# A change to a kernel

A Trainium2 kernel in raw Bass. Each change is traced through the code before it is run; then its result is given, and at the end why.

## The inputs

From the reference program:

~~~python
kernel_name = 'mk_conv_seq_d4_conv_nchw256_r4_36d872'
~~~

The reference program's inputs, by name, type and shape:

~~~text
x: float32 [4, 64, 16, 16]
L0_conv_Wq: float32 [32, 64]
L0_conv_bq: float32 [32]
L0_conv_Wk: float32 [32, 64]
L0_conv_bk: float32 [32]
L0_conv_Wv: float32 [64, 64]
L0_conv_bv: float32 [64]
L1_conv_Wf: float32 [8, 64]
L1_conv_bf: float32 [8]
L1_conv_Wg: float32 [8, 64]
L1_conv_bg: float32 [8]
L1_conv_Wh: float32 [64, 64]
L1_conv_bh: float32 [64]
L1_conv_gamma: float32 [1]
L2_conv_Wq: float32 [64, 64]
L2_conv_Wk: float32 [64, 64]
L2_conv_Wv: float32 [64, 64]
L2_conv_gamma: float32 [1]
L3_conv_gn_w: float32 [64]
L3_conv_gn_b: float32 [64]
L3_conv_qkv_w: float32 [192, 64]
L3_conv_qkv_b: float32 [192]
L3_conv_proj_w: float32 [64, 64]
L3_conv_proj_b: float32 [64]
L3_conv_gproj_w: float32 [64, 64]
L3_conv_gproj_b: float32 [64]
~~~

## The kernel

This version passes the check below. Parts that the changes do not touch are left out, as marked.

~~~python
from contextlib import ExitStack
import numpy as np
import concourse.bass as bass
from concourse import mybir
B, C, N = 4, 64, 256
PAIRS = 2
P = 128
HALF = N // 2
HID0 = 32
HID1 = 8
HEADS, HD = 8, 8
GROUP = 2
KINDS3 = 3
Q_LOW = (2, 3)
K_LOW = (1, 3)
QUAD = 32
MAXROW = KINDS3 * HD
HPG = P // QUAD
EPS = 1e-5
VALUES0 = 4
GROUPS = [
    [("w0", P), ("cols", 16)],
# ... lines 23 to 27 left out
COLS = ["b0", "b1", "bv0", "gamma1", "gamma2", "bq3", "bk3", "ones_rows",
        "gn_w", "gn_b", "proj_b", "gproj_b", "minus_ones_rows", "bv3"]
def places():
    at, where, spans = 0, {}, []
    for group in GROUPS:
        first = at
        for name, width in group:
            where[name] = (at, width)
            at += width
        spans.append((first, at))
    return where, spans, at
def conv_attention_chain(nc: bass.Bass, x: bass.AP, pack: bass.AP, out: bass.AP):
    f32, f32r = mybir.dt.float32, mybir.dt.float32r
    ALU, ACT, AX = mybir.AluOpType, mybir.ActivationFunctionType, mybir.AxisListType
# ... lines 42 to 44 left out
    R = range(PAIRS)
    UNITS = 4 * PAIRS
    with ExitStack() as ctx:
        def sb(name, shape, dt=f32):
            return ctx.enter_context(nc.sbuf_tensor(name, shape, dt))
        def pair_sb(name, shape, dt=f32):
            return [sb(f"{name}{p}", shape, dt) for p in R]
        def pair_sem(name):
            return [ctx.enter_context(nc.semaphore(f"{name}{p}")) for p in R]
        W = sb("W", [P, width])
        def w(name):
            a, n = where[name]
            return W[:, a:a + n]
        def col(name):
            a = where["cols"][0] + COLS.index(name)
            return W[:, a:a + 1]
        ident = w("ident")
        ident_r = sb("ident_r", [P, P], f32r)
        idle = sb("idle", [P, N], f32r)
        one_rows = sb("one_rows", [P, P])
        feature_bias = sb("feature_bias", [P, 2])
        X = pair_sb("X", [P, N])
# ... lines 67 to 69 left out
        V = pair_sb("V", [P, 2, P])
        VS = pair_sb("VS", [P, 2, P])
        NM = [[sb(f"NM{p}{b}", [P, 2]) for b in range(2)] for p in R]
        SUM = pair_sb("SUM", [P, 2, 2])
        RS = pair_sb("RS", [P, 2, 2])
        RB = pair_sb("RB", [P, N])
        ATT = pair_sb("ATT", [P, N])
        E = [[sb(f"E{p}{b}", [P, 2, N]) for b in range(2)] for p in R]
        ET = [[sb(f"ET{p}{b}", [P, 2, N]) for b in range(2)] for p in R]
        ST6 = pair_sb("ST6", [P, 6])
        MV = pair_sb("MV", [P, 2])
        GM = pair_sb("GM", [P, 9])
        half_pow = sb("half_pow", [P, 1])
        XN = pair_sb("XN", [P, N])
        QH, QL = pair_sb("QH", [P, N], f32r), pair_sb("QL", [P, N], f32r)
        KH, KL = pair_sb("KH", [P, N], f32r), pair_sb("KL", [P, N], f32r)
        sel = {k: sb(f"sel_{k}", [P, 2, HEADS, QUAD], f32r) for k in ("qh", "ql", "kh", "kl")}
        QKS = [sb(f"QKS{i}", [P, 2, N], f32r) for i in range(4)]
        QSA = [sb(f"QSA{i}", [P, N], f32r) for i in range(2)]
        NM3 = [sb(f"NM3{i}", [P, 2, HPG]) for i in range(2)]
        AUGW = [sb(f"AUGW{i}", [P, 2, P], f32r) for i in range(2)]
        E3 = [sb(f"E3{i}", [P, HPG, 2, N]) for i in range(3)]
        VA = pair_sb("VA", [P, 2, 2, HEADS, QUAD])
        OS = [sb(f"OS{i}", [P, 2, N]) for i in range(2)]
        R3 = [sb(f"R3{i}", [P, 4, HPG]) for i in range(2)]
        ON = pair_sb("ON", [P, 2, 2, C])
        OT = pair_sb("OT", [P, N])
        Y = pair_sb("Y", [P, N])
        PS = [ctx.enter_context(nc.psum_tensor(f"PS{p}", [P, 2048], f32)) for p in R]
        bank_a = [PS[p][:, 0:512] for p in R]
        bank_b = [PS[p][:, 512:1024] for p in R]
        bank_c = [PS[p][:, 1024:1536] for p in R]
        bank_d = [PS[p][:, 1536:2048] for p in R]
# ... lines 103 to 107 left out
        k3_banks = [bank_b[0][:, 0:N], stack_bank[:, 0:N]]
        q3_banks = [bank_a[0][:, 0:N], stack_bank[:, N:2 * N]]
# ... lines 110 to 113 left out
        w_loaded = [ctx.enter_context(nc.semaphore(f"w_loaded{g}")) for g in range(len(GROUPS))]
        prep_vector = ctx.enter_context(nc.semaphore("prep_vector"))
        ones_set = ctx.enter_context(nc.semaphore("ones_set"))
        idle_set = ctx.enter_context(nc.semaphore("idle_set"))
        prep_pool = ctx.enter_context(nc.semaphore("prep_pool"))
        q_made, k_made, v_made = pair_sem("q_made"), pair_sem("k_made"), pair_sem("v_made")
        q_out, k_out, v_out = pair_sem("q_out"), pair_sem("k_out"), pair_sem("v_out")
        a2_made = ctx.enter_context(nc.semaphore("a2_made"))
        a2_out = ctx.enter_context(nc.semaphore("a2_out"))
# ... lines 123 to 134 left out
        group_mean, rstd, xn_out, gfeat_made = (pair_sem(n) for n in
                                                ("group_mean", "rstd", "xn_out", "gfeat_made"))
        q_high, q_low, k_high, k_low = (pair_sem(n) for n in ("q_high", "q_low", "k_high", "k_low"))
        stacked, stack_out, scores3, maxima3, max_high, max_parts = (
            ctx.enter_context(nc.semaphore(n)) for n in
            ("stacked", "stack_out", "scores3", "maxima3", "max_high", "max_parts"))
        aug_made, aug_out, scores_t, exps3, mixed3 = (
            ctx.enter_context(nc.semaphore(n)) for n in
            ("aug_made", "aug_out", "scores_t", "exps3", "mixed3"))
        o_out, o_out_v, turned3, recips3, on_out = (
            ctx.enter_context(nc.semaphore(n))
            for n in ("o_out", "o_out_v", "turned3", "recips3", "on_out"))
        second_norm = ctx.enter_context(nc.semaphore("second_norm"))
        out_bias_made = ctx.enter_context(nc.semaphore("out_bias_made"))
        back_made, ot_out, proj_made = (
            ctx.enter_context(nc.semaphore(n)) for n in ("back_made", "ot_out", "proj_made"))
        y_out, stored = pair_sem("y_out"), pair_sem("stored")
        def rows_of_maxima(u):
            return AUGW[u % 2][:, :, :].rearrange("q h (j r) -> q h j r", r=QUAD)
        def t_of(u, two):
            return t_late if two == 1 and u >= 6 else t_banks
        def mix_of(u):
            if u == 6:
                return bank_b[0][:, 0:N]
            if u == 7:
                return bank_a[1][:, 0:N]
            return mix_bank[:, 0:N]
        def score_bank(two):
            return (s_low, s_high)[two]
        block = ctx.enter_context(nc.Block())
        @block.sync
        def _(sp):
            for p in R:
                sp.dma_start(X[p][:, :], x_pairs[p]).then_inc(x_loaded[p], 16)
            for g, (a, z) in enumerate(spans):
                if g not in (0, VALUES0):
                    sp.dma_start(W[:, a:z], pack[:, a:z]).then_inc(w_loaded[g], 16)
            for p in R:
                sp.wait_ge(y_out[p], 1)
                sp.dma_start(out_pairs[p], Y[p][:, :]).then_inc(stored[p], 16)
            for p in R:
                sp.wait_ge(stored[p], 16)
        ZEROED = 2 * PAIRS + len(sel) + 1
        PREPARED = ZEROED + PAIRS + 1 + 2 * KINDS3
        @block.gpsimd
        def _(pool):
# ... lines 181 to 188 left out
            for p in R:
                pool.memset(VA[p].rearrange("t h b e r -> t (h b e) r")[:, :, HD:HD + 1], 1.0)\
                    .then_inc(prep_pool, 1)
            pool.wait_ge(w_loaded[1], 16)
            pool.tensor_copy(ident_r[:, :], ident).then_inc(prep_pool, 1)
            fold = ident.rearrange("p (b h d) -> p b h d", b=2, d=HD)
            for side, low in (("q", Q_LOW), ("k", K_LOW)):
                for kind in range(KINDS3):
                    part = side + ("l" if kind in low else "h")
                    pool.tensor_copy(sel[part][:, :, :, kind * HD:(kind + 1) * HD], fold)\
                        .then_inc(prep_pool, 1)
            def group_rstd(p):
                pool.wait_ge(stat[p], (5, 6)[p])
                pool.tensor_tensor(GM[p][:, 3:4], GM[p][:, 2:3], half_pow[:, :], ALU.pow)\
                    .then_inc(rstd[p], 1)
            def parts_of_maxima(u):
                rows, maxima_u = rows_of_maxima(u), NM3[u % 2][:, :, :]
                pool.wait_ge(maxima3, 2 * u + 2)
                if u >= 2:
                    pool.wait_ge(aug_made, u - 1)
                pool.tensor_copy(rows[:, :, :, MAXROW], maxima_u).then_inc(max_high, 1)
                pool.wait_ge(max_high, u + 1)
                pool.tensor_tensor(rows[:, :, :, MAXROW + 1], maxima_u,
                                   rows[:, :, :, MAXROW].bitcast(f32), ALU.subtract)\
                    .then_inc(max_parts, 1)
            def second_factors():
                m = GM[1]
                pool.wait_ge(rstd[1], 1)
                pool.tensor_tensor(m[:, 4:5], m[:, 3:4], col("gn_w"), ALU.mult)\
                    .then_inc(second_norm, 1)
                pool.wait_ge(second_norm, 1)
                pool.tensor_scalar(m[:, 5:6], m[:, 8:9], m[:, 4:5], col("gn_b"), ALU.mult,
                                   ALU.subtract).then_inc(second_norm, 1)
            def second_normalised():
                m = GM[1]
                pool.wait_ge(second_norm, 2)
                pool.tensor_scalar(m[:, 6:7], MV[1][:, 0:1], m[:, 4:5], m[:, 5:6], ALU.mult,
                                   ALU.subtract).then_inc(second_norm, 1)
                pool.tensor_scalar(XN[1][:, :], X[1][:, :], m[:, 4:5], m[:, 5:6], ALU.mult,
                                   ALU.subtract).then_inc(xn_out[1], 1)
            group_rstd(0)
            group_rstd(1)
            second_factors()
            parts_of_maxima(0)
            second_normalised()
            for u in range(1, UNITS):
                parts_of_maxima(u)
        @block.tensor
        def _(pe):
            def keep_clock(n, bank):
                for _ in range(n):
                    pe.matmul(bank[:, 0:N], idle[:, 0:P], idle[:, :], start=True, stop=True)
            def halves(t, rows, half):
                return t[rows, half * HALF:(half + 1) * HALF]
            def values(layer, tokens, p):
                if layer == 0:
                    pe.wait_ge(w_loaded[VALUES0], 16)
                bank = v3_bank if layer == 3 else bank_c[p][:, 0:N]
                if layer == 3 and p == 1:
                    pe.wait_ge(stat[1], 8)
                for half in range(2):
                    mm = pe.matmul(bank[:, half * P:(half + 1) * P],
                                   tokens[:, half * HALF:(half + 1) * HALF], w(f"wv{layer}"),
                                   start=True, stop=True)
                mm.then_inc(v_made[p], 1)
            def values1(p):
                if p == 0:
                    pe.wait_ge(ones_set, 1)
                for half in range(2):
                    to = bank_c[p][:, N + half * P:N + (half + 1) * P]
                    pe.matmul(to, one_rows[:, :], w("vb1"), start=True, stop=False)
                    mm = pe.matmul(to, X[p][:, half * HALF:(half + 1) * HALF], w("wv1"),
                                   start=False, stop=True)
                mm.then_inc(v_made[p], 1)
            def spread_reciprocals(layer, p):
                pe.wait_ge(recips[p], layer + 1)
                if layer == 0 and p == 1:
                    pe.wait_ge(rows_out[0], 1)
                elif layer == 2:
                    pe.wait_ge(rows_out[1 - p], 1 + p)
                for half in range(2):
                    at = p * N + half * HALF
                    for b in range(2):
                        mm = pe.matmul(bank_d[1][b * C:(b + 1) * C, at:at + HALF],
                                       RS[p][:, b, half:half + 1].broadcast_to([P, C]),
                                       ident, start=True, stop=True)
                mm.then_inc(rows_made[p], 1)
            def project(layer, p):
                if layer == 0:
                    pe.wait_ge(x_loaded[p], 16)
                    if p == 0:
                        pe.wait_ge(w_loaded[0], 16)
                else:
                    if p == 0:
                        pe.wait_ge(w_loaded[layer], 16)
                    pe.wait_ge(x_new[p], layer)
                if layer == 2 and p == 0:
                    pe.wait_ge(a2_out, 1)
                lhs = A2[:, :] if layer == 2 else w(f"w{layer}")
                pe.matmul(bank_a[p][:, 0:N], lhs, X[p][:, :], start=True, stop=True)\
                    .then_inc(q_made[p], 1)
            def query_key_product():
                pe.wait_ge(w_loaded[2], 16)
                pe.matmul(bank_d[0][:, 0:P], w("nq2"), w("nk2"), start=True, stop=True)\
                    .then_inc(a2_made, 1)
            def out_bias_product():
                pe.wait_ge(w_loaded[3], 16)
                pe.matmul(bank_d[0][:, P:P + 1], w("wp3"), col("bv3"), start=True,
                          stop=True).then_inc(out_bias_made, 1)
            def score(layer, p):
                pe.wait_ge(q_out[p], layer + 1)
                if layer < 2:
                    pe.wait_ge(k_out[p], layer + 1)
                lhs = Qs[p]
                rhs = X[p] if layer == 2 else K0s[p]
                size = C if layer == 2 else QUAD
                for half in range(2):
                    for b in range(2):
                        rows = slice(b * size, (b + 1) * size)
                        bank = (bank_a, bank_b)[b][p]
                        mm = pe.matmul(bank[:, half * N:(half + 1) * N], halves(lhs, rows, half),
                                       rhs[rows, :], start=True, stop=True)
                        if half == 1:
                            mm.then_inc(scores[p], 1)
            def turn(layer, b, p):
                bank = (bank_a, bank_b)[b][p]
                pe.wait_ge(exps[p], 2 * layer + b + 1)
                if layer == 0 and p == 0 and b == 0:
                    pe.wait_ge(w_loaded[1], 16)
                for m in range(2):
                    for n in range(2):
                        tp = pe.transpose(bank[:, m * N + n * HALF:m * N + (n + 1) * HALF],
                                          E[p][b][:, n, m * HALF:(m + 1) * HALF], ident)
                tp.then_inc(turned[p], 1)
            def mix(layer, p):
                pe.wait_ge(v_out[p], layer + 1)
                if layer != 1:
                    pe.wait_ge(turned_out[p], layer // 2 + 1)
                    pe.wait_ge(turned_out1[p], layer // 2 + 1)
                lhs, rhs = (VS[p], E[p]) if layer == 1 else (V[p], ET[p])
                for m in range(2):
                    for b in range(2):
                        mm = pe.matmul(bank_c[p][b * C:(b + 1) * C, 0:N],
                                       lhs[:, m, b * C:(b + 1) * C], rhs[b][:, m, :],
                                       start=(m == 0), stop=(m == 1))
                mm.then_inc(mixed[p], 1)
            def group_means(p):
                pe.wait_ge(stat[p], 2)
                if p == 1:
                    pe.wait_ge(v_out[0], 4)
                pe.matmul(mean_banks[p][:, 0:2], w("gavg"), MV[p][:, :], start=True, stop=True)\
                    .then_inc(group_mean[p], 1)
            def project3(p):
                if p == 0:
                    pe.wait_ge(w_loaded[3], 16)
                    pe.wait_ge(stat[0], 8)
                else:
                    pe.wait_ge(second_norm, 3)
                    pe.wait_ge(stack_out, 4)
                pe.matmul(mean_banks[p][:, 0:1], w("wg3"), GM[p][:, 6:7], start=True, stop=True)\
                    .then_inc(gfeat_made[p], 1)
                pe.wait_ge(xn_out[p], 1)
                pe.matmul(k3_banks[p], w("wk3"), XN[p][:, :], start=True, stop=True)\
                    .then_inc(k_made[p], 1)
                pe.matmul(q3_banks[p], w("wq3"), XN[p][:, :], start=True, stop=True)\
                    .then_inc(q_made[p], 1)
            def stack(u):
                p, b, g = u // 4, u // 2 % 2, u % 2
                if u == 0:
                    pe.wait_ge(prep_pool, PREPARED)
                else:
                    pe.wait_ge(stack_out, u)
                if u == 4:
                    pe.wait_ge(q_low[1], 1)
                for i, side, hi, lo, high, low in ((1, "k", KH, KL, k_high, k_low),
                                                   (0, "q", QH, QL, q_high, q_low)):
                    if u % 4 == 0:
                        pe.wait_ge(high[p], 1)
                        pe.wait_ge(low[p], 1)
                    for part, t in (("h", hi), ("l", lo)):
                        lhs = sel[side + part][:, b, g * HPG:(g + 1) * HPG, :]
                        mm = pe.matmul(stack_bank[:, i * N:(i + 1) * N],
                                       lhs.rearrange("c h r -> c (h r)"), t[p][:, :],
                                       start=(part == "h"), stop=(part == "l"))
                mm.then_inc(stacked, 1)
            def score3(u, two):
                pe.wait_ge(stack_out, u + 1)
                if u > 0:
                    pe.wait_ge(maxima3, 2 * u - 1 + two)
                elif two == 1:
                    pe.wait_ge(x_new[1], 3)
                bank = score_bank(two)
                for half in range(2):
                    for j in (2 * two, 2 * two + 1):
                        rows = slice(j * QUAD, j * QUAD + MAXROW)
                        at = (j % 2) * 2 * N + half * N
                        mm = pe.matmul(bank[:, at:at + N],
                                       QKS[u % 4][rows, 0, half * HALF:(half + 1) * HALF],
                                       QKS[u % 4][rows, 1, :], start=True, stop=True)
                mm.then_inc(scores3, 1)
            def max_rows(u):
                pe.wait_ge(max_parts, u + 1)
                if u == 1:
                    pe.wait_ge(stat[1], 8)
                elif u == 2:
                    pe.wait_ge(v_out[1], 4)
                elif u > 2:
                    pe.wait_ge(o_out, u - 2)
                for half in range(2):
                    mm = pe.matmul(row_bank[:, half * HALF:(half + 1) * HALF],
                                   AUGW[u % 2][:, half, :], ident_r[:, :], start=True, stop=True)
                mm.then_inc(aug_made, 1)
            def score_t(u, two):
                pe.wait_ge(aug_out, u + 1)
                if u == 0 and two == 0:
                    pe.wait_ge(turned_out[1], 2)
                    pe.wait_ge(turned_out1[1], 2)
                elif u == 6 and two == 1:
                    pe.wait_ge(maxima3, 2 * UNITS)
                elif u == 7:
                    pe.wait_ge(exps3, 13 + two)
                else:
                    pe.wait_ge(exps3, 2 * u + two)
                for m in range(2):
                    for j in (2 * two, 2 * two + 1):
                        rows = slice(j * QUAD, (j + 1) * QUAD)
                        at = (j % 2) * 2 * N + m * N
                        mm = pe.matmul(t_of(u, two)[:, at:at + N],
                                       QKS[u % 4][rows, 1, m * HALF:(m + 1) * HALF],
                                       QSA[u % 2][rows, :], start=True, stop=True)
                mm.then_inc(scores_t, 1)
            def mix3(u):
                p, b, g = u // 4, u // 2 % 2, u % 2
                pe.wait_ge(exps3, 2 * u + 2)
                pe.wait_ge(v_out[p], 4)
                if u < 6:
                    pe.wait_ge(aug_out, u + 3)
                if 0 < u < 6:
                    pe.wait_ge(o_out, u)
                if u == 6:
                    pe.wait_ge(maxima3, 2 * UNITS - 1)
                for m in range(2):
                    for j in range(HPG):
                        mm = pe.matmul(mix_of(u)[j * QUAD:(j + 1) * QUAD, :],
                                       VA[p][:, m, b, g * HPG + j, :], E3[u % 3][:, j, m, :],
                                       start=(m == 0), stop=(m == 1))
                mm.then_inc(mixed3, 1)
            def turn3(batch, groups, n):
                if n != 4:
                    pe.wait_ge(o_out, (2, 4, 5, 0, 6)[n - 1])
                if n in (3, 4):
                    pe.wait_ge(o_out_v, n - 2)
                if n in (3, 5):
                    pe.wait_ge(on_out, n - 1)
                if n == 1:
                    pe.wait_ge(stack_out, UNITS)
                if n == 2:
                    pe.wait_ge(maxima3, 2 * UNITS - 1)
                if n == 4:
                    pe.wait_ge(exps3, 15)
                bank = (stack_bank, turn_bank, turn_bank, turn_late)[batch]
                for g in groups:
                    for half in range(2):
                        at = (2 * g + half) * P
                        tp = pe.transpose(bank[:, at:at + P],
                                          OS[batch % 2][:, g, half * HALF:(half + 1) * HALF], ident)
                tp.then_inc(turned3, 1)
            def back3(p):
                pe.wait_ge(on_out, (2, 5)[p])
                bank = (stack_bank, back_late)[p]
                if p == 1:
                    pe.wait_ge(exps3, 2 * UNITS)
                for half in range(2):
                    tp = pe.transpose(bank[:, half * HALF:(half + 1) * HALF],
                                      ON[p][:, half, :, :].rearrange("q b c -> q (b c)"), ident)
                tp.then_inc(back_made, 1)
            def out3(p):
                pe.wait_ge(ot_out, p + 1)
                bank = (stack_bank, back_late)[p]
                pe.matmul(bank[:, 0:N], w("wp3"), OT[p][:, :], start=True, stop=True)\
                    .then_inc(proj_made, 1)
            pe.wait_ge(idle_set, 1)
            keep_clock(9, bank_d[0])
            project(0, 0)
            project(0, 1)
            score(0, 0)
            keep_clock(2, bank_d[0])
            score(0, 1)
            values(0, X[0], 0)
            values(0, X[1], 1)
            keep_clock(4, bank_d[0])
            turn(0, 0, 0)
            turn(0, 1, 0)
            spread_reciprocals(0, 0)
            mix(0, 0)
            query_key_product()
            turn(0, 0, 1)
            project(1, 0)
            turn(0, 1, 1)
            spread_reciprocals(0, 1)
            score(1, 0)
            mix(0, 1)
            values1(0)
            project(1, 1)
            mix(1, 0)
            score(1, 1)
# ... lines 495 to 505 left out
            mix(2, 0)
            keep_clock(4, bank_b[0])
            turn(2, 0, 1)
            values(2, X[1], 1)
            group_means(0)
            turn(2, 1, 1)
            spread_reciprocals(2, 1)
            keep_clock(6, bank_b[0])
            project3(0)
            mix(2, 1)
            stack(0)
            values(3, XN[0], 0)
            score3(0, 0)
            score3(0, 1)
            stack(1)
            group_means(1)
            keep_clock(4, bank_b[1])
            score3(1, 0)
            stack(2)
            keep_clock(6, bank_b[1])
            score3(1, 1)
            max_rows(0)
            stack(3)
            keep_clock(2, bank_b[1])
            score_t(0, 0)
            score3(2, 0)
            project3(1)
            score3(2, 1)
            score_t(0, 1)
            max_rows(1)
            values(3, XN[1], 1)
            score_t(1, 0)
            score3(3, 0)
            score3(3, 1)
            max_rows(2)
            stack(4)
            score_t(1, 1)
            mix3(0)
            score_t(2, 0)
            score3(4, 0)
            score3(4, 1)
            max_rows(3)
            stack(5)
            score_t(2, 1)
            mix3(1)
            score_t(3, 0)
            score3(5, 0)
            score3(5, 1)
            max_rows(4)
            stack(6)
            score_t(3, 1)
            mix3(2)
            score_t(4, 0)
            score3(6, 0)
            score3(6, 1)
            max_rows(5)
            stack(7)
            score_t(4, 1)
            mix3(3)
            score_t(5, 0)
            score3(7, 0)
            score3(7, 1)
            max_rows(6)
            turn3(0, (0, 1), 1)
            score_t(5, 1)
            mix3(4)
            score_t(6, 0)
            score_t(6, 1)
            max_rows(7)
            turn3(1, (0, 1), 2)
            score_t(7, 0)
            mix3(5)
            score_t(7, 1)
            mix3(6)
            turn3(2, (0, 1), 3)
            turn3(3, (0,), 4)
            mix3(7)
            back3(0)
            pe.wait_ge(exps3, 2 * UNITS)
            turn3(3, (1,), 5)
            out3(0)
            keep_clock(2, spare_late)
            back3(1)
            keep_clock(3, spare_late)
            out3(1)
        @block.scalar
        def _(act):
            def queries(layer, p):
                if layer == 0 and p == 0:
                    act.wait_ge(w_loaded[0], 16)
                act.wait_ge(q_made[p], layer + 1)
                if layer < 2:
                    rows = slice(0, 2 * HID0)
                    act.activation(Qs[p][rows, :], bank_a[p][rows, 0:N], ACT.Identity,
                                   bias=col(f"b{layer}")[rows, :]).then_inc(q_out[p], 1)
                else:
                    act.activation(Qs[p][:, :], bank_a[p][:, 0:N], ACT.Copy).then_inc(q_out[p], 1)
            def product_out():
                act.wait_ge(a2_made, 1)
                act.activation(A2[:, :], bank_d[0][:, 0:P], ACT.Copy).then_inc(a2_out, 1)
            def values_copy(layer, p):
                act.wait_ge(v_made[p], layer + 1)
                act.activation(V[p][:, :, :].rearrange("t h c -> t (h c)"), bank_c[p][:, 0:N],
                               ACT.Copy).then_inc(v_out[p], 1)
            def exponents(layer, b, p):
                bank = (bank_a, bank_b)[b][p]
                act.wait_ge(maxima[p], 2 * layer + b + 1)
                for half in range(2):
                    e = act.activation(E[p][b][:, half, :], bank[:, half * N:(half + 1) * N],
                                       ACT.Exp, bias=NM[p][b][:, half:half + 1],
                                       accum_out=SUM[p][:, b, half:half + 1])
                e.then_inc(exps[p], 1)
            def reciprocals_copy(layer, p):
                act.wait_ge(rows_made[p], layer // 2 + 1)
                act.activation(RB[p][:, :], bank_d[1][:, p * N:(p + 1) * N], ACT.Copy)\
                    .then_inc(rows_out[p], 1)
            def turned_copy(layer, p):
                act.wait_ge(turned[p], 2 * (layer // 2) + 1)
                act.activation(ET[p][0][:, :, :].rearrange("m h n -> m (h n)"), bank_a[p][:, :],
                               ACT.Copy).then_inc(turned_out[p], 1)
            def high_parts(p):
                act.wait_ge(k_made[p], 1)
                act.wait_ge(stat[p], (9, 7)[p])
                if p == 1:
                    act.wait_ge(q_made[1], 4)
                act.activation(KH[p][:, :], k3_banks[p], ACT.Identity, bias=GM[p][:, 2:3])\
                    .then_inc(k_high[p], 1)
                act.wait_ge(q_made[p], 4)
                act.activation(QH[p][:, :], q3_banks[p], ACT.Identity, bias=col("bq3"))\
                    .then_inc(q_high[p], 1)
            def values3(p):
                act.wait_ge(v_made[p], 4)
                if p == 0:
                    act.wait_ge(prep_pool, PREPARED)
                else:
                    act.wait_ge(aug_out, 2)
                act.activation(VA[p].rearrange("t h b e r -> t (h b) e r")[:, :, :, 0:HD],
                               v3_bank.rearrange("t (x e d) -> t x e d", e=HEADS, d=HD),
                               ACT.Copy).then_inc(v_out[p], 1)
            def stack_copy(u):
                act.wait_ge(stacked, u + 1)
                if u >= 4:
                    act.wait_ge(scores_t, 2 * u - 6)
                act.activation(QKS[u % 4][:, :, :].rearrange("r i n -> r (i n)"), stack_bank[:, :],
                               ACT.Identity, bias=col("ones_rows")).then_inc(stack_out, 1)
            def exps_t(u, two):
                act.wait_ge(scores_t, 2 * u + two + 1)
                if u >= 3:
                    act.wait_ge(mixed3, u - 2)
                act.activation(
                    E3[u % 3][:, 2 * two:2 * two + 2, :, :].rearrange("k j m q -> k (j m q)"),
                    t_of(u, two)[:, :], ACT.Exp, scale=float(HD) ** -0.5).then_inc(exps3, 1)
            def o_copy(u):
                act.wait_ge(mixed3, u + 1)
                if u >= 4:
                    act.wait_ge(turned3, u // 2 - 1)
                act.activation(OS[u // 2 % 2][:, u % 2, :], mix_of(u), ACT.Copy).then_inc(o_out, 1)
            def ot_copy(p):
                act.wait_ge(back_made, p + 1)
                act.activation(OT[p][:, :], (stack_bank, back_late)[p][:, 0:N], ACT.Copy)\
                    .then_inc(ot_out, 1)
            for g in (0, VALUES0):
                a, z = spans[g]
                act.dma_start(W[:, a:z], pack[:, a:z]).then_inc(w_loaded[g], 16)
            act.preload_act_table(ACT.Exp)
            queries(0, 0)
            queries(0, 1)
# ... lines 673 to 697 left out
            exponents(2, 1, 1)
            turned_copy(2, 1)
            values_copy(2, 1)
            reciprocals_copy(2, 1)
            high_parts(0)
            stack_copy(0)
            values3(0)
            stack_copy(1)
            stack_copy(2)
            stack_copy(3)
            exps_t(0, 0)
            high_parts(1)
            exps_t(0, 1)
            values3(1)
            exps_t(1, 0)
            stack_copy(4)
            exps_t(1, 1)
            o_copy(0)
            exps_t(2, 0)
            stack_copy(5)
            exps_t(2, 1)
            o_copy(1)
            exps_t(3, 0)
            stack_copy(6)
            exps_t(3, 1)
            o_copy(2)
            exps_t(4, 0)
            stack_copy(7)
            exps_t(4, 1)
            o_copy(3)
            exps_t(5, 0)
            exps_t(5, 1)
            o_copy(4)
            exps_t(6, 0)
            exps_t(6, 1)
            exps_t(7, 0)
            exps_t(7, 1)
            o_copy(7)
            ot_copy(0)
            ot_copy(1)
        @block.vector
        def _(dve):
            dve.memset(idle[:, :].bitcast(f32), 0.0).then_inc(idle_set, 1)
            dve.wait_ge(w_loaded[0], 16)
            for i, name in enumerate(("bk3", "proj_b")):
                dve.scalar_tensor_tensor(feature_bias[:, i:i + 1], col("gproj_b"), 0.1, col(name),
                                         ALU.mult, ALU.add).then_inc(prep_vector, 1)
            def keys(layer, p):
                rows = slice(2 * HID0, 4 * HID0)
                dve.wait_ge(q_made[p], layer + 1)
                dve.tensor_scalar(K0s[p][:, :], bank_a[p][rows, 0:N], col(f"b{layer}")[rows, :],
                                  None, ALU.add).then_inc(k_out[p], 1)
            def row_maxima(layer, b, p):
                bank = (bank_a, bank_b)[b][p]
                dve.wait_ge(scores[p], 2 * layer + b + 1)
                dve.tensor_reduce(NM[p][b][:, :], bank.rearrange("r (h c) -> r h c", h=2), AX.X,
                                  ALU.max, negate=True).then_inc(maxima[p], 1)
            def reciprocals(layer, p):
                dve.wait_ge(exps[p], 2 * layer + 2)
                dve.reciprocal(RS[p][:, :, :], SUM[p][:, :, :]).then_inc(recips[p], 1)
            def scale_values(p):
                dve.wait_ge(v_made[p], 2)
                dve.wait_ge(recips[p], 2)
                dve.tensor_tensor(
                    VS[p].rearrange("t h (b c) -> t h b c", b=2),
                    bank_c[p][:, N:2 * N].rearrange("t (h b c) -> t h b c", h=2, b=2),
                    RS[p].rearrange("t b h -> t h b").unsqueeze(3).broadcast_to([P, 2, 2, C]),
                    ALU.mult).then_inc(v_out[p], 1)
            def turned_copy(layer, p):
                dve.wait_ge(turned[p], 2 * (layer // 2) + 2)
                dve.tensor_copy(ET[p][1][:, :, :].rearrange("m h n -> m (h n)"), bank_b[p][:, :])\
                    .then_inc(turned_out1[p], 1)
            def residual(layer, p):
                dve.wait_ge(mixed[p], layer + 1)
                if layer == 1:
                    dve.scalar_tensor_tensor(X[p][:, :], bank_c[p][:, 0:N], col("gamma1"),
                                             X[p][:, :], ALU.mult, ALU.add).then_inc(x_new[p], 1)
                    return
                dve.wait_ge(rows_out[p], layer // 2 + 1)
                dve.tensor_tensor(ATT[p][:, :], bank_c[p][:, 0:N], RB[p][:, :], ALU.mult)\
                    .then_inc(attended[p], 1)
                dve.wait_ge(attended[p], layer // 2 + 1)
                dve.scalar_tensor_tensor(X[p][:, :], ATT[p][:, :],
                                         col("bv0" if layer == 0 else "gamma2"), X[p][:, :],
                                         ALU.add if layer == 0 else ALU.mult, ALU.add)\
                    .then_inc(x_new[p], 1)
            def small(p, n, ins):
                ins.then_inc(stat[p], 1)
                dve.wait_ge(stat[p], n)
            def statistics(p):
                dve.wait_ge(x_new[p], 3)
                small(p, 1, dve.bn_stats(ST6[p][:, :], X[p][:, :]))
                small(p, 2, dve.bn_aggr(MV[p][:, :], ST6[p][:, :]))
            def group_variance(p):
                m = GM[p]
                dve.wait_ge(group_mean[p], 1)
                if p == 1:
                    dve.tensor_copy(m[:, 8:9], mean_banks[1][:, 0:1]).then_inc(stat[1], 1)
                dve.tensor_tensor(m[:, 0:1], MV[p][:, 0:1], mean_banks[p][:, 0:1], ALU.subtract)\
                    .then_inc(stat[p], 1)
                small(p, 4 + p, dve.tensor_scalar(m[:, 7:8], mean_banks[p][:, 1:2], EPS, None,
                                                  ALU.add))
                small(p, 5 + p, dve.scalar_tensor_tensor(m[:, 2:3], m[:, 0:1], m[:, 0:1], m[:, 7:8],
                                                     ALU.mult, ALU.add))
            def normalise():
                p, m = 0, GM[0]
                dve.wait_ge(rstd[p], 1)
                small(p, 6, dve.tensor_tensor(m[:, 4:5], m[:, 3:4], col("gn_w"), ALU.mult))
                small(p, 7, dve.scalar_tensor_tensor(m[:, 5:6], mean_banks[p][:, 0:1], m[:, 4:5],
                                                     col("gn_b"), ALU.mult, ALU.subtract))
                dve.scalar_tensor_tensor(m[:, 6:7], MV[p][:, 0:1], m[:, 4:5], m[:, 5:6],
                                         ALU.mult, ALU.subtract).then_inc(stat[p], 1)
                dve.tensor_scalar(XN[p][:, :], X[p][:, :], m[:, 4:5], m[:, 5:6], ALU.mult,
                                  ALU.subtract).then_inc(xn_out[p], 1)
            def out_bias():
                dve.wait_ge(out_bias_made, 1)
                dve.wait_ge(prep_vector, 2)
                dve.tensor_tensor(feature_bias[:, 1:2], bank_d[0][:, P:P + 1],
                                  feature_bias[:, 1:2], ALU.add).then_inc(prep_vector, 1)
            def global_feature(p):
                m = GM[p]
                dve.wait_ge(gfeat_made[p], 1)
                if p == 0:
                    dve.wait_ge(prep_vector, 3)
                for column, i in ((2, 0), (1, 1)):
                    dve.scalar_tensor_tensor(m[:, column:column + 1], mean_banks[p][:, 0:1], 0.1,
                                             feature_bias[:, i:i + 1], ALU.mult, ALU.add)\
                        .then_inc(stat[p], 1)
            def low_queries(p):
                dve.wait_ge(q_high[p], 1)
                dve.scalar_tensor_tensor(QL[p][:, :], q3_banks[p], col("bq3"),
                                         QH[p][:, :].bitcast(f32), ALU.add, ALU.subtract)\
                    .then_inc(q_low[p], 1)
            def low_keys(p):
                dve.wait_ge(k_high[p], 1)
                if p == 1:
                    dve.wait_ge(q_high[1], 1)
                dve.scalar_tensor_tensor(KL[p][:, :], k3_banks[p], GM[p][:, 2:3],
                                         KH[p][:, :].bitcast(f32), ALU.add, ALU.subtract)\
                    .then_inc(k_low[p], 1)
            def maxima_of(u, two):
                dve.wait_ge(scores3, 2 * u + two + 1)
                if u >= 2:
                    dve.wait_ge(max_parts, u - 1)
                to = NM3[u % 2][:, :, 2 * two:2 * two + 2].rearrange("q h j -> q j h")
                dve.tensor_reduce(to, score_bank(two).rearrange("q (j h k) -> q j h k", j=2, h=2),
                                  AX.X, ALU.max, negate=True).then_inc(maxima3, 1)
            def add_max_rows(u):
                dve.wait_ge(aug_made, u + 1)
                if u == 1:
                    dve.wait_ge(v_made[1], 4)
                if u >= 2:
                    dve.wait_ge(scores_t, 2 * u - 2)
                dve.scalar_tensor_tensor(QSA[u % 2][:, :], row_bank, col("minus_ones_rows"),
                                         QKS[u % 4][:, 0, :].bitcast(f32), ALU.add, ALU.add)\
                    .then_inc(aug_out, 1)
            def o_copy_v(u):
                dve.wait_ge(mixed3, u + 1)
                dve.wait_ge(turned3, u // 2 - 1)
                dve.tensor_copy(OS[u // 2 % 2][:, u % 2, :], mix_of(u)).then_inc(o_out_v, 1)
            def divide3(batch, groups, n):
                p, b = divmod(batch, 2)
                dve.wait_ge(turned3, n)
                for_groups = slice(2 * groups[0], 2 * groups[-1] + 2)
                bank = (stack_bank, turn_bank, turn_bank, turn_late)[batch]
                src = bank.rearrange("q (x j r) -> q x j r", x=4, r=QUAD)[:, for_groups]
                dve.reciprocal(R3[batch % 2][:, for_groups, :], src[:, :, :, HD]).then_inc(recips3, 1)
                dve.wait_ge(recips3, n)
                for g in groups:
                    to = ON[p][:, :, b, g * HPG * HD:(g + 1) * HPG * HD]
                    rows = slice(2 * (g - groups[0]), 2 * (g - groups[0]) + 2)
                    d = dve.tensor_tensor(
                        to.rearrange("q h (j d) -> q h j d", d=HD), src[:, rows, :, 0:HD],
                        R3[batch % 2][:, 2 * g:2 * g + 2, :].unsqueeze(3)
                        .broadcast_to([P, 2, HPG, HD]), ALU.mult)
                d.then_inc(on_out, 1)
            def result(p):
                dve.wait_ge(proj_made, p + 1)
                dve.scalar_tensor_tensor(Y[p][:, :], (stack_bank, back_late)[p][:, 0:N],
                                         GM[p][:, 1:2], X[p][:, :], ALU.add, ALU.add)\
                    .then_inc(y_out[p], 1)
# ... lines 879 to 913 left out
            turned_copy(2, 1)
            normalise()
            global_feature(0)
            low_keys(0)
            low_queries(0)
            residual(2, 1)
            statistics(1)
            maxima_of(0, 0)
            group_variance(1)
            maxima_of(0, 1)
            maxima_of(1, 0)
            add_max_rows(0)
            maxima_of(1, 1)
            global_feature(1)
            maxima_of(2, 0)
            maxima_of(2, 1)
            add_max_rows(1)
            low_keys(1)
            low_queries(1)
            maxima_of(3, 0)
            add_max_rows(2)
            maxima_of(3, 1)
            maxima_of(4, 0)
            add_max_rows(3)
            maxima_of(4, 1)
            maxima_of(5, 0)
            add_max_rows(4)
            maxima_of(5, 1)
            maxima_of(6, 0)
            add_max_rows(5)
            maxima_of(6, 1)
            maxima_of(7, 0)
            add_max_rows(6)
            maxima_of(7, 1)
            divide3(0, (0, 1), 1)
            add_max_rows(7)
            divide3(1, (0, 1), 2)
            o_copy_v(5)
# ... lines 952 to 957 left out
def packed(i):
    where, _, width = places()
    pack = np.zeros((P, width), np.float32)
    def put(name, t):
        a, n = where[name]
        pack[:t.shape[0], a:a + t.shape[1]] = t
    def both(name, wt):
        a, _ = where[name]
        for b in range(2):
            pack[b * C:(b + 1) * C, a + b * C:a + b * C + wt.shape[1]] = wt
    def column(name, v):
        pack[:, where["cols"][0] + COLS.index(name)] = v
    for side, name in enumerate(("L0_conv_Wq", "L0_conv_Wk")):
        for b in range(2):
            at = where["w0"][0] + (2 * side + b) * HID0
            pack[b * C:(b + 1) * C, at:at + HID0] = i[name].T
    both("wv0", i["L0_conv_Wv"].T)
    both("wv1", i["L1_conv_Wh"].T)
# ... lines 976 to 978 left out
    qkv, qkv_b = i["L3_conv_qkv_w"], i["L3_conv_qkv_b"]
    both("wq3", qkv[0:C].T)
    both("wk3", qkv[C:2 * C].T)
    both("wv3", qkv[2 * C:3 * C].T)
    both("wg3", i["L3_conv_gproj_w"].T)
    both("wp3", i["L3_conv_proj_w"].T)
    a, _ = where["w1"]
    for side, name in enumerate(("L1_conv_Wf", "L1_conv_Wg")):
        for b in range(2):
            at = a + side * C + b * QUAD
            pack[b * C:(b + 1) * C, at:at + HID1] = i[name].T
    pack[0:1, where["vb1"][0]:where["vb1"][0] + P] = np.tile(i["L1_conv_bh"], 2)
    column("b0", np.concatenate([np.tile(i["L0_conv_bq"], 2), np.tile(i["L0_conv_bk"], 2)]))
    for side, name in enumerate(("L1_conv_bf", "L1_conv_bg")):
        for b in range(2):
            at = side * C + b * QUAD
            pack[at:at + HID1, where["cols"][0] + COLS.index("b1")] = i[name]
    column("bv0", np.tile(i["L0_conv_bv"], 2))
    column("gamma1", i["L1_conv_gamma"][0])
    column("gamma2", i["L2_conv_gamma"][0])
    column("bq3", np.tile(qkv_b[0:C], 2))
    column("bk3", np.tile(qkv_b[C:2 * C], 2))
    column("bv3", np.tile(qkv_b[2 * C:], 2))
    for name, v in (("gn_w", i["L3_conv_gn_w"]), ("gn_b", i["L3_conv_gn_b"]),
                    ("proj_b", i["L3_conv_proj_b"]), ("gproj_b", i["L3_conv_gproj_b"])):
        column(name, np.tile(v, 2))
    rows = np.arange(P)
    ones = (rows % QUAD == MAXROW) | (rows % QUAD == MAXROW + 1)
    column("ones_rows", ones)
    column("minus_ones_rows", -1.0 * ones)
    put("ident", np.eye(P))
    put("gavg", (rows[:, None] // GROUP == rows[None, :] // GROUP) / GROUP)
    return pack
def kernel(**inputs):
    import concourse.bacc as bacc
    from concourse.bass_utils import run_bass_kernel_spmd
    inputs = {k: np.asarray(v) for k, v in inputs.items()}
    arrays = {"x": np.ascontiguousarray(inputs["x"]), "pack": packed(inputs)}
    nc = bacc.Bacc("TRN2", target_bir_lowering=False, num_devices=1)
    args = [nc.dram_tensor(n, a.shape, mybir.dt.from_np(a.dtype), kind="ExternalInput").ap()
            for n, a in arrays.items()]
    args.append(nc.dram_tensor("out", (B, C, 16, 16), mybir.dt.float32, kind="ExternalOutput").ap())
    conv_attention_chain(nc, *args)
    return run_bass_kernel_spmd(nc, [arrays], core_ids=[0]).results[0]["out"]
~~~

## The check

Each version is built for the chip and then run in the instruction-level simulator with its race detector on. The run must end, and the outputs must be finite and agree with the reference within bounds. A version can fail by a data race, a semaphore race, a deadlock, NaN or inf, wrong values, a read of memory that it has not written, or a refusal by the build. The simulator fills memory that was never written with NaN and refuses most reads of bytes that still belong to an earlier tile. The race detector takes semaphore waits and drains, with what follows from them, as order. Queue order serves between TensorE's matmuls and transposes, except in the row-tile case below; on another engine it does not order a compute instruction's write after an earlier compute instruction's read, whatever the distance. It also counts as data races, when nothing orders them, two engines on one PSUM bank and 32-partition quadrant, reads included; two matmuls from different row tiles of one tiling mode into one bank and quadrant; and two Pool instructions in which different Q7 cores both read or both write the same 16 partitions, the cores being counted from each operand's start partition. A wait on an engine's compute instruction covers its earlier compute instructions. Most reads of SBUF or PSUM bytes last written under another tensor's name are refused, padding included.

## Change 1, to the kernel above

~~~diff
--- before.py
+++ after.py
@@ -409,17 +409,15 @@
                     pe.wait_ge(exps3, 13 + two)
                 else:
                     pe.wait_ge(exps3, 2 * u + two)
-                for m in range(2):
-                    for j in (2 * two, 2 * two + 1):
-                        rows = slice(j * QUAD, (j + 1) * QUAD)
-                        at = (j % 2) * 2 * N + m * N
-                        mm = pe.matmul(t_of(u, two)[:, at:at + N],
-                                       QKS[u % 4][rows, 1, m * HALF:(m + 1) * HALF],
-                                       QSA[u % 2][rows, :], start=True, stop=True)
+                for j in range(HPG):
+                    rows = slice(j * QUAD, (j + 1) * QUAD)
+                    mm = pe.matmul(t_of(u, two)[:, j * N:(j + 1) * N],
+                                   QKS[u % 4][rows, 1, two * HALF:(two + 1) * HALF],
+                                   QSA[u % 2][rows, :], start=True, stop=True)
                 mm.then_inc(scores_t, 1)
             def mix3(u):
                 p, b, g = u // 4, u // 2 % 2, u % 2
-                pe.wait_ge(exps3, 2 * u + 2)
+                pe.wait_ge(exps3, 2 * u + 1)
                 pe.wait_ge(v_out[p], 4)
                 if u < 6:
                     pe.wait_ge(aug_out, u + 3)
@@ -428,6 +426,7 @@
                 if u == 6:
                     pe.wait_ge(maxima3, 2 * UNITS - 1)
                 for m in range(2):
+                    pe.wait_ge(exps3, 2 * u + 1 + m)
                     for j in range(HPG):
                         mm = pe.matmul(mix_of(u)[j * QUAD:(j + 1) * QUAD, :],
                                        VA[p][:, m, b, g * HPG + j, :], E3[u % 3][:, j, m, :],
@@ -653,8 +652,8 @@
                 if u >= 3:
                     act.wait_ge(mixed3, u - 2)
                 act.activation(
-                    E3[u % 3][:, 2 * two:2 * two + 2, :, :].rearrange("k j m q -> k (j m q)"),
-                    t_of(u, two)[:, :], ACT.Exp, scale=float(HD) ** -0.5).then_inc(exps3, 1)
+                    E3[u % 3][:, :, two, :], t_of(u, two).rearrange("k (j q) -> k j q", j=HPG),
+                    ACT.Exp, scale=float(HD) ** -0.5).then_inc(exps3, 1)
             def o_copy(u):
                 act.wait_ge(mixed3, u + 1)
                 if u >= 4:
~~~

### Trace

1. The hunks.
- Hunk 1, `score_t`: the loop over `m` and two heads becomes a loop over `j in range(HPG)`, with `two` now the key half. It touches `t_of(u, two)` (PSUM columns `j * N:(j + 1) * N`), `QKS[u % 4]`, `QSA[u % 2]`, `scores_t`.
- Hunk 1, `mix3`: the first wait on `exps3` drops from `2 * u + 2` to `2 * u + 1`.
- Hunk 2, `mix3`: a wait `exps3 >= 2 * u + 1 + m` is added inside the `m` loop. It touches `E3[u % 3]`, `mix_of(u)`.
- Hunk 3, `exps_t`: the output becomes `E3[u % 3][:, :, two, :]`, and the input is viewed as `k j q` with `j=HPG`.

2. Size of the target. `HPG = P // QUAD` = 4 and `N` = 256. The definitions of `t_banks` and `t_late` are left out. The old code wrote at `at = (j % 2) * 2 * N + m * N`, which gives 0, 256, 512, 768, each 256 wide. The old `exps_t` read `t_of(u, two)[:, :]` into `E3[...][:, 2 * two:2 * two + 2, :, :]`, which holds 2 × 2 × 256 = 1024 elements. So the view is 1024 fp32 columns, 4096 bytes per partition. The Trainium skill, "PSUM — Partial Sum Buffer", gives a bank as 2 KiB, 512 fp32 values, so the view has the size of two banks. The new writes cover `0:256`, `256:512`, `512:768`, `768:1024`, the same range, and each is below the 512-column limit.

3. Old mapping of row tiles to columns, run by hand. With `two = 0`: j = 0 reads partitions 0–31 and writes columns 0–255 (m = 0) and 256–511 (m = 1). j = 1 reads partitions 32–63 and writes 512–767 and 768–1023. With `two = 1`, j = 2 (64–95) takes the first 512 columns and j = 3 (96–127) the second 512. The term `(j % 2) * 2 * N` therefore gives each row tile of one call its own 512 columns.

4. New mapping, run by hand for u = 0, `two = 0`.
- j = 0: operands `QKS[0][0:32, 1, 0:128]` and `QSA[0][0:32, :]`, output columns 0–255.
- j = 1: partitions 32–63, output columns 256–511.
- j = 2: partitions 64–95, output columns 512–767.
- j = 3: partitions 96–127, output columns 768–1023.
Each stationary operand is 32 × 128, so each output covers 128 partitions, all four quadrants. The Trainium skill, "TensorE: Matmul & The Clock Gate", states that the row tile follows the start partition of the operands and that K = 32 matmuls in distinct row groups run concurrently, a few nanoseconds apart. The four matmuls are four row tiles of one tiling mode. The pattern is the same for u = 3 (`QKS[3]`, `QSA[1]`) and for u = 7, where `two = 1` goes to `t_late`.

5. Do two row tiles now share a bank? If the view starts on a bank boundary, j = 0 and j = 1 both write the first bank and j = 2 and j = 3 the second. If it started 256 columns into a bank, j = 1 and j = 2 would share one. Four adjacent 1 KiB pieces cannot lie in four separate 2 KiB banks, so the finding does not hang on the omitted definition. Is there an order between them? The loop body holds only `pe.matmul(...)`; the single `mm.then_inc(scores_t, 1)` follows the loop, and every wait of `score_t` precedes it. The check accepts queue order between TensorE instructions except in the row-tile case, and counts two matmuls from different row tiles of one tiling mode into one bank and quadrant as a data race. The PSUM page of the Trainium skill agrees: different row tiles may not access one bank at the same time, even at disjoint columns, and software must synchronise them. The pair j = 0, j = 1 in `score_t(0, 0)` is such a race on every schedule.

6. Does the build refuse anything earlier? The start partitions 0, 32, 64, 96 all appeared in the old `rows` slices over both values of `two`, with the same operand shapes and `f32r` type. The activation reads PSUM as `[128, 4, 256]` with steps 256 and 1. It writes `E3[...][:, :, two, :]` as `[128, 4, 256]` fp32 in SBUF with steps 512 and 1. The counts match at 1024, ScalarE may read PSUM and write SBUF, and the steps stay inside one row of 2048 elements. No tensor or semaphore is added.

7. Values. `mix3` reads `E3[u % 3][:, j, m, :]` as head j, key half m. The new `exps_t(u, two)` writes `[:, j, two, :]` from columns `j * N`, which hold `QKS[rows j, 1, two * HALF:...]` against `QSA[rows j, :]`: head j, key half `two`. The old code put head j, key half m at the same place. The two calls together write all of `E3[u % 3]` before use, so the numbers are unchanged.

8. The `exps3` waits in `mix3`. `exps_t(u, two)` raises `exps3` to `2u + two + 1`. For u = 0, m = 0 needs 1 and m = 1 needs 2. For u = 3 the values are 7 and 8; for u = 7 they are 15 and 16, and 16 = `2 * UNITS` is the final count. Half m reads only what `exps_t(u, m)` wrote. All increments come from ScalarE, and the largest value waited for is the old `2 * u + 2`, so no new cycle and no ambiguous wait arises. The added wait closes the read.

9. Overlap opened by the weaker first wait. The m = 0 matmuls of `mix3(u)` may now run while `exps_t(u, 1)` reads `t_of(u, 1)` and writes `E3[:, :, 1, :]`. The SBUF bytes are disjoint from `[:, j, 0, :]`. In PSUM, `mix3(u)` for u < 6 comes after `score_t(u, 1)`, whose scores are still unread, so `mix_bank` sharing a bank with them would matter. `mix_of(6)` is `bank_b[0]` and `mix_of(7)` is `bank_a[1]`; whether these overlap `t_late` or `t_banks` is decided by lines left out. This stays a possible second fault, later than step 5.

10. Reuse of buffers. `score_t(u, two)` waits `exps3 >= 2u + two`, so the previous read of `t_banks` is finished; each call still fills the whole view. `exps_t` waits `mixed3 >= u - 2` before overwriting `E3[u % 3]`, and `mixed3` rides on the last m = 1 matmul. `stack_copy(4)` waits `scores_t >= 2`, and `add_max_rows(2)` waits `scores_t >= 2`: both calls of unit 0 are done. The increment sits on the j = 3 matmul, and the check lets a wait on a compute instruction cover the engine's earlier compute instructions. These waits hold.

11. Weighing. Shapes, values and semaphore counts are sound. The certain fault is step 5: adjacent row tiles write one PSUM bank with no wait between them, first at `score_t(0, 0)`, before any changed `exps_t` or `mix3` runs. The overlap of step 9 is only possible, comes later, and would be of the same kind. The forecast is a failure by data race.

Verdict before the run: it fails with a data race (chance of passing: 3 in 100).

### Result

The version failed with a data race.

~~~text
PsumBankConflict: PSUM bank conflict (core 0): PE WRITE(PS1) and the earlier PE WRITE(PS1) both use PSUM bank 4, partitions 0-31, and nothing orders them: the earlier instruction is PE instruction #199 and engine PE is only synchronized with PE instructions through #192. PSUM collision: two Tensor Engine matmuls from different row tiles (stationary operands at SBUF partitions 0 and 32, tiling mode 32x128) write the same PSUM bank quadrant (partitions 0-127 and 0-127) without ordering. The PE array runs different row tiles of one tiling mode concurrently; on trn2 this is NRT error 1004 (PSUM_COLLISION) at 4 or more fp32 columns per matmul and silently wrong sums at 1-2 columns.
Prior Instruction I-416 :  PE Matmult wait:S[turned_out11]>=2 out=[dt.float32@PS1_set:[[2048, 128], [1, 256]]] in=[dt.float32r@QSA0_set:[[256, 32], [1, 256]], dt.float32r@QKS0_set+256:[[512, 32], [1, 128]]] start_tensor_calc=True stop_tensor_calc=True tile_size=(32, 128) tile_position=(0, 0) 
Current Instruction I-417 :  PE Matmult out=[dt.float32@PS1_set+256:[[2048, 128], [1, 256]]] in=[dt.float32r@QSA0_set+8192:[[256, 32], [1, 256]], dt.float32r@QKS0_set+16640:[[512, 32], [1, 128]]] start_tensor_calc=True stop_tensor_calc=True tile_size=(32, 128) tile_position=(32, 0) 
~~~

## Trying a fix

Step 5 found this fault. The message's matmuls I-416 and I-417 are j = 0 and j = 1 of `score_t(0, 0)`: row tiles 0 and 32, `PS1` columns 0 and 256, both in bank 4. PE is synchronized only through #192, before the earlier #199.

~~~diff
--- before.py
+++ after.py
@@ -120,4 +120,5 @@
         q_out, k_out, v_out = pair_sem("q_out"), pair_sem("k_out"), pair_sem("v_out")
         a2_made = ctx.enter_context(nc.semaphore("a2_made"))
+        first_tiles = ctx.enter_context(nc.semaphore("first_tiles"))
         a2_out = ctx.enter_context(nc.semaphore("a2_out"))
         scores = pair_sem("scores")
@@ -410,9 +411,13 @@
                 else:
                     pe.wait_ge(exps3, 2 * u + two)
-                for j in range(HPG):
+                for j in (0, 2, 1, 3):
+                    if j == 1:
+                        pe.wait_ge(first_tiles, 2 * u + two + 1)
                     rows = slice(j * QUAD, (j + 1) * QUAD)
                     mm = pe.matmul(t_of(u, two)[:, j * N:(j + 1) * N],
                                    QKS[u % 4][rows, 1, two * HALF:(two + 1) * HALF],
                                    QSA[u % 2][rows, :], start=True, stop=True)
+                    if j == 2:
+                        mm.then_inc(first_tiles, 1)
                 mm.then_inc(scores_t, 1)
             def mix3(u):
~~~

Heads 0 and 2 write separate banks; heads 1 and 3 start only after a wait covering both, so no two row tiles meet unordered in one bank. The calls run in the order of `2 * u + two`, so the count is right, and PE waits only on an earlier matmul. The last matmul still raises `scores_t`. Remaining risks are one more semaphore and the earlier m = 0 half of `mix3`, whose banks likely differ from those being read. Chance of passing: 90 in 100.

The patched version passed the check.

The patch cures the fault: j = 1 and 3 wait for j = 0 and 2. It gives up overlap between those pairs; the single wait also holds j = 3 for j = 0, in another bank. The race-free run bears out the forecast's guess at left-out banks, not tried on a chip. "the earlier m = 0 half of `mix3`" is true only of `mix3(7)`; earlier units already have `exps3 >= 2 * u + 2` from preceding `score_t` waits.

## Why change 1 failed

Queue order does not order matmuls of different row tiles of one tiling mode into one bank and quadrant, even at disjoint columns. The check and the message state this, and the Trainium skill, "PSUM — Partial Sum Buffer", agrees. Before the change each row tile owned a bank within a call, and waits separated calls that reuse a view. A chip would be harmed: that page reports error 1004 at 4 or more fp32 columns per matmul, and these write 256.

The trace in hindsight. The forecast was right, and steps 4 and 5 decided it. Two steps are partly false, without touching the forecast. Step 9 is wrong for u < 7: the PE stream reaches `mix3(u)` only after a later `score_t` wait that already covers `exps_t(u, 1)`. For u < 5 that wait is `exps3 >= 2 * u + 3` in `score_t(u + 1, 1)`; for u = 5 it is 13 in `score_t(7, 0)`, and for u = 6 it is 14 in `score_t(7, 1)`. The weaker wait therefore opens an overlap only at `mix3(7)`. Step 10 gives every `score_t` the wait `exps3 >= 2u + two`, but `score_t(0, 0)` waits on `turned_out[1]` and `turned_out1[1]`, `score_t(6, 1)` on `maxima3`, and u = 7 on `exps3 >= 13 + two`.

Step 2 inferred the 1024-column view from the old code because `t_banks` is left out. The message settles the alignment doubt of step 5: `t_banks` starts at `PS1` column 0, as `bank_a[1]` does. The definition of `t_late` is left out; that heads 0 and 2, like heads 1 and 3, write separate banks there is borne out by the patched version's race-free run. The build accepted the version, confirming step 6. The patched version keeps the rest of the change, so its pass bears out the values of step 7 and the split `exps3` waits of step 8. It also leaves `mix3(7)` free to write `bank_a[1]` while `exps_t(7, 1)` reads `t_late`, and no race was reported there, so the second fault that step 9 thought possible did not appear.

To carry over. When a loop of matmuls whose operands fill only part of the 128 rows is regrouped, list for each matmul its operand start partition, its output bank (column divided by 512) and its output quadrants. Two different row tiles of one tiling mode that write one bank and quadrant need a semaphore wait or a drain between them, even at disjoint columns; otherwise their outputs must go to separate banks or quadrants.
